# A change to a kernel

A Trainium2 kernel in raw Bass for eight cores. Each change is traced through the code before it is run; then its result is given, and at the end why.

## The inputs

From the reference program:

~~~python
kernel_name = 'mk_seq_postln_d1_jaxref_1024_44a54b'
def setup_inputs(seed: int = 0):
    np.random.seed(seed)
    _w = jnp.asarray
    def _L0_attn_setup():
        import jax, jax.numpy as jnp
        import numpy as np
        import math
        B, T, D = (4, 2048, 1024)
        H = 16
        HD = D // H
        LAT = 128
        ROPE = 32
        EPS = 1e-06
        def rms_norm(x, g):
            rms = jnp.sqrt(jnp.mean(x * x, axis=-1, keepdims=True) + EPS)
            return g * (x / rms)
        key = jax.random.key(seed)
        ks = jax.random.split(key, 7)
        s = lambda fan_in: 1.0 / math.sqrt(fan_in)
        x = jax.random.normal(ks[0], (B, T, D), dtype=jnp.float32)
        Wq = jax.random.normal(ks[1], (D, D), dtype=jnp.float32) * s(D)
        Wkv = jax.random.normal(ks[2], (D, LAT), dtype=jnp.float32) * s(D)
        Wk = jax.random.normal(ks[3], (LAT, H * ROPE), dtype=jnp.float32) * s(LAT)
        Wv = jax.random.normal(ks[4], (LAT, H * (HD - ROPE)), dtype=jnp.float32) * s(LAT)
        Wo = jax.random.normal(ks[5], (D, D), dtype=jnp.float32) * s(D)
        q_g = jnp.ones((HD,), dtype=jnp.float32)
        k_g = jnp.ones((ROPE,), dtype=jnp.float32)
        return {'x': x, 'Wq': Wq, 'Wkv': Wkv, 'Wk': Wk, 'Wv': Wv, 'Wo': Wo, 'q_g': q_g, 'k_g': k_g}
    _L0_attn_in = _L0_attn_setup()
    def _L0_ffn_setup():
        import jax, jax.numpy as jnp
        import numpy as np
        HIDDEN = 1024
        INNER = 4096
        def _weight_quant(w):
            scale = 1.0 / jnp.clip(jnp.mean(jnp.abs(w)), 1e-05)
            wq = jnp.clip(jnp.round(w * scale), -1.0, 1.0) / scale
            return w + jax.lax.stop_gradient(wq - w)
        def _act_quant(x):
            scale = 127.0 / jnp.clip(jnp.max(jnp.abs(x), axis=-1, keepdims=True), 1e-05)
            xq = jnp.clip(jnp.round(x * scale), -128.0, 127.0) / scale
            return x + jax.lax.stop_gradient(xq - x)
        def _bitlinear(x, w):
            return jnp.einsum('bsi,oi->bso', _act_quant(x), _weight_quant(w))
        key = jax.random.key(seed)
        k0, k1, k2, k3 = jax.random.split(key, 4)
        x = jax.random.normal(k0, (4, 2048, HIDDEN), dtype=jnp.float32)
        w_gate = jax.random.normal(k1, (INNER, HIDDEN), dtype=jnp.float32) / np.sqrt(HIDDEN)
        w_up = jax.random.normal(k2, (INNER, HIDDEN), dtype=jnp.float32) / np.sqrt(HIDDEN)
        w_down = jax.random.normal(k3, (HIDDEN, INNER), dtype=jnp.float32) / np.sqrt(INNER)
        return {'x': x, 'w_gate': w_gate, 'w_up': w_up, 'w_down': w_down}
    _L0_ffn_in = _L0_ffn_setup()
    _d = {
        "L0_attn_x": _L0_attn_in["x"],
        "L0_attn_Wq": _L0_attn_in["Wq"],
        "L0_attn_Wkv": _L0_attn_in["Wkv"],
        "L0_attn_Wk": _L0_attn_in["Wk"],
        "L0_attn_Wv": _L0_attn_in["Wv"],
        "L0_attn_Wo": _L0_attn_in["Wo"],
        "L0_attn_q_g": _L0_attn_in["q_g"],
        "L0_attn_k_g": _L0_attn_in["k_g"],
        "L0_ffn_w_gate": _L0_ffn_in["w_gate"],
        "L0_ffn_w_up": _L0_ffn_in["w_up"],
        "L0_ffn_w_down": _L0_ffn_in["w_down"],
    }
    _x0 = _d["L0_attn_x"]
    _d["L0_attn_x"] = jax.random.normal(jax.random.fold_in(jax.random.key(seed), 1), (4, 4096, 1024), dtype=_x0.dtype)
    del _x0
    return _d
~~~

## The kernel

This version passes the check below. Parts that the changes do not touch are left out, as marked.

~~~python
import numpy as np
import concourse.bass as bass
import concourse.mybir as mybir
from contextlib import ExitStack
from concourse.bass_utils import run_bass_kernel_spmd
F32 = mybir.dt.float32
BF16 = mybir.dt.bfloat16
FP8 = mybir.dt.float8e4
AF = mybir.ActivationFunctionType
ALU = mybir.AluOpType
AX = mybir.AxisListType.X
MAGIC = float(np.float32(1.5 * 2 ** 23))
T = 4096
D = 1024
OWN = 2048
INNER = 4096
class Ctr:
    __slots__ = ("h", "v")
    def __init__(self, h):
        self.h = h
        self.v = 0
class Prog:
    ENGS = ("tensor", "vector", "scalar", "gpsimd", "sync")
    def __init__(self):
        self.q = {e: [] for e in self.ENGS}
        self.past = {e: {} for e in self.ENGS}
    def op(self, eng, fn, after=(), inc=None, n=1):
        need = {}
        for tok in after:
            if tok is None:
                continue
            c, v = tok
            if v > self.past[eng].get(id(c), 0) and v > need.get(id(c), (c, 0))[1]:
                need[id(c)] = (c, v)
        for k, (c, v) in need.items():
            self.past[eng][k] = v
        mark = None
        if inc is not None:
            inc.v += n
            mark = (inc, inc.v)
# ... lines 41 to 44 left out
        def runner(ops):
            def run(e):
                for fn, waits, inc in ops:
                    for h, v in waits:
                        e.wait_ge(h, v)
                    if fn is None:
                        continue
                    inst = fn(e)
                    if inc is not None:
                        inst.then_inc(inc[0], inc[1])
            return run
# ... lines 56 to 59 left out
class Ring:
    def __init__(self, bufs):
        self.bufs = list(bufs)
        self.free = [None] * len(self.bufs)
        self.held = [False] * len(self.bufs)
        self.i = 0
    def add(self, buf, tok):
        self.bufs.append(buf)
        self.free.append(tok)
        self.held.append(False)
    def take(self):
        for _ in self.bufs:
            k = self.i % len(self.bufs)
            self.i += 1
            if not self.held[k]:
                self.held[k] = True
                return k
        raise RuntimeError("no buffer is free")
    def give(self, k, tok):
        self.held[k] = False
        self.free[k] = tok
def build_nc():
    nc = bass.Bass("TRN2", target_bir_lowering=False)
    dx = nc.dram_tensor("xt", [8, 128, 4096], F32, kind="ExternalInput").ap()
    dxo = nc.dram_tensor("xo", [OWN, D], F32, kind="ExternalInput").ap()
    dwq = nc.dram_tensor("wq", [128, 8192], F32, kind="ExternalInput").ap()
    dwkv = nc.dram_tensor("wkv", [128, 1024], F32, kind="ExternalInput").ap()
    dwk = nc.dram_tensor("wk", [128, 512], F32, kind="ExternalInput").ap()
    dwv = nc.dram_tensor("wv", [128, 512], F32, kind="ExternalInput").ap()
    dwo = nc.dram_tensor("woef", [128, 4096], F32, kind="ExternalInput").ap()
    dwf = nc.dram_tensor("wffn", [24, 128, 4096], F32, kind="ExternalInput").ap()
    dgc = nc.dram_tensor("gcol", [128, 2], F32, kind="ExternalInput").ap()
    dgr = nc.dram_tensor("grow", [128, 64], F32, kind="ExternalInput").ap()
    dhf = nc.dram_tensor("hflag", [128, 1], F32, kind="ExternalInput").ap()
    dy = nc.dram_tensor("y", [OWN, D], F32, kind="ExternalOutput").ap()
    sW = nc.dram_tensor("scr_w", [24, 128, 1024], F32, kind="Internal").ap()
    sx1 = nc.dram_tensor("scr_x1", [OWN, D], F32, kind="Internal").ap()
    sxq = nc.dram_tensor("scr_xq", [OWN, D], BF16, kind="Internal").ap()
    P = Prog()
    es = ExitStack()
    with es:
        sem = lambda n: Ctr(es.enter_context(nc.semaphore(n)))
        cT, cA, cV, cG = sem("cT"), sem("cA"), sem("cV"), sem("cG")
        def pe(fn, after=(), sig=False):
            return P.op("tensor", fn, after, cT if sig else None)
        def act(fn, after=()):
            return P.op("scalar", fn, after, cA)
        def dve(fn, after=()):
            return P.op("vector", fn, after, cV)
        def pool(fn, after=()):
            return P.op("gpsimd", fn, after, cG)
        def dma(eng, out, in_, s, after=()):
            return P.op(eng, lambda e: e.dma_start(out=out, in_=in_), after, s, 16)
        def xpose(out, in_, s, after=()):
            return P.op("sync", lambda e: e.dma_start_transpose(out=out, in_=in_), after, s, 16)
        sb = lambda name, shape, dt: es.enter_context(nc.sbuf_tensor(name, shape, dt))
        psb = lambda name, shape, dt: es.enter_context(nc.psum_tensor(name, shape, dt))
        tri = sb("tri", [128, 128], BF16)
        bd32 = sb("bd32", [128, 128], BF16)
        ones32 = sb("ones32", [128, 32], BF16)
        onesf = sb("onesf", [128, 128], F32)
        mhalf = sb("mhalf", [128, 1], F32)
        epsc = sb("epsc", [128, 1], F32)
        gcol = sb("gcol_sb", [128, 2], F32)
        grow = sb("grow_sb", [128, 64], F32)
        hflag = sb("hflag_sb", [128, 1], F32)
        gq = sb("gq", [128, 1], F32)
        negM = sb("negM", [128, 1], F32)
        wabs = sb("wabs", [128, 48], F32)
        wsum = sb("wsum", [128, 3], F32)
        swb = sb("swb", [128, 3], F32)
        wthr = sb("wthr", [128, 6], F32)
        swgu = sb("swgu", [128, 1], F32)
        xsA = sb("xsA", [128, 16], F32)
        xsT = sb("xsT", [128, 16], F32)
        xsC = sb("xsC", [128, 16], F32)
        st6 = sb("st6", [128, 2 * 12], F32)
        mv = sb("mv", [128, 2 * 4], F32)
# ... lines 138 to 145 left out
        R = sb("R", [128, 17408], F32)
        S = sb("S", [128, 8192], F32)
        rv = lambda a, n: R[:, a:a + n]
        h0 = [rv(0, 4096), rv(4096, 4096)]
        hE = rv(8192, 2048).bitcast(BF16)
        NW = 4
        wbuf4 = [rv(10240 + 1024 * k, 1024) for k in range(NW)]
        wbuf = [w.bitcast(FP8) for w in wbuf4]
        hm = [rv(14336 + 512 * k, 512) for k in range(2)]
        hq = [rv(15360 + 512 * k, 512).bitcast(BF16) for k in range(2)]
        tg = [rv(16384 + 512 * k, 512) for k in range(2)]
        NF, KEEP = 6, 2
        fw = [rv(2048 * k, 2048) for k in range(NF)]
        fq4 = [rv((12288, 12800, 16896)[k], 512) for k in range(3)]
        fq = [q.bitcast(FP8) for q in fq4]
        fb = rv(13312, 1024).bitcast(BF16)
        junk = rv(14336, 1024).bitcast(BF16)
        kvT = [rv(15360 + 256 * k, 256).bitcast(BF16) for k in range(2)]
        wkv = rv(15872, 512).bitcast(BF16)
        wk = rv(16384, 256).bitcast(BF16)
        wv = rv(16640, 256).bitcast(BF16)
        wq = S[:, 0:4096].bitcast(BF16)
        xt = [S[:, 4096:6144].bitcast(BF16), S[:, 6144:8192].bitcast(BF16)]
        xqT = [S[:, 1024 * k:1024 * k + 1024].bitcast(BF16) for k in range(2)]
        woef = S[:, 2048:4096].bitcast(BF16)
        r_t = [S[:, 4096:5120], sb("r_t1", [128, D], F32)[:]]
        n_t = S[:, 5120:6144]
        xq_t = S[:, 6144:6656].bitcast(BF16)
# ... lines 174 to 178 left out
        ab = lambda name, shape, dt: att.enter_context(nc.sbuf_tensor(name, shape, dt))
# ... lines 180 to 182 left out
        NPT = 3
        PT = [ab(f"PT{k}", [128, 2048], BF16) for k in range(NPT)]
        sq = [PT[0][:, 512 * k:512 * k + 512] for k in range(4)]
        lnb = [PT[1][:, 1024 * k:1024 * k + 1024].bitcast(F32) for k in range(2)]
        rsb = [PT[2][:, 1024 * k:1024 * k + 1024].bitcast(F32) for k in range(2)]
        qS, qW, qWo = sem("qS"), sem("qW"), sem("qWo")
        dma("sync", gcol[:], dgc, qS)
        dma("sync", grow[:], dgr, qS)
        t_small = dma("sync", hflag[:], dhf, qS)
        dma("gpsimd", wkv, dwkv, qW)
        dma("gpsimd", wk, dwk, qW)
        t_w = dma("gpsimd", wv, dwv, qW)
        pool(lambda e: e.memset(mhalf[:], -0.5))
        t_eps = pool(lambda e: e.memset(epsc[:], 1e-6))
        pool(lambda e: e.memset(onesf[:], 1.0))
        pool(lambda e: e.memset(ones32[:], 1.0))
        t = pool(lambda e: e.memset(tri[:], 1.0))
        pool(lambda e: e.affine_select(tri[:], tri[:], [[1, 128]], ALU.is_ge, 0.0,
                                       base=0, channel_multiplier=-1), [t])
        t = pool(lambda e: e.memset(bd32[:], 1.0))
        for j in range(4):
            t = pool(lambda e, j=j: e.affine_select(
                bd32[:, 32 * j:32 * j + 32], bd32[:, 32 * j:32 * j + 32], [[0, 32]],
                ALU.is_ge, 0.0, base=-32 * j, channel_multiplier=1), [t])
            t = pool(lambda e, j=j: e.affine_select(
                bd32[:, 32 * j:32 * j + 32], bd32[:, 32 * j:32 * j + 32], [[0, 32]],
                ALU.is_ge, 0.0, base=32 * j + 31, channel_multiplier=-1), [t])
        t_const = t
        t = dve(lambda e: e.scalar_tensor_tensor(gq[:], gcol[:, 0:1], 0.125, gcol[:, 1:2],
                                                 ALU.mult, ALU.mult), [t_small])
        t = dve(lambda e: e.tensor_mul(grow[:, 0:32], grow[:, 0:32], grow[:, 32:64]), [t_small])
        t = dve(lambda e: e.tensor_reduce(negM[:], grow[:, 0:32], AX, ALU.max,
                                          apply_absolute_value=True), [t])
        t_gq = dve(lambda e: e.tensor_scalar_mul(
            negM[:], negM[:], -1.01 * 0.125 * 8.0 * float(np.sqrt(32.0))), [t])
        qF = [sem(f"qF{k}") for k in range(NF)]
        qFo = [sem(f"qFo{k}") for k in range(3)]
        wring = Ring([w[:] for w in ps_w])
        def f0_items(wi):
            return ([("sum", wi, j) for j in range(16)]
                    + [("keep", wi, j) for j in range(16 - KEEP, 16)]
                    + [("quant", wi, j) for j in range(16 - KEEP)])
        fill = [it for wi in range(3) for it in f0_items(wi)]
        order = [("x", 0, 0), ("x", 0, 1)] + [("wq", q, 0) for q in range(4)]
        for c5 in range(8):
            n = (10, 5)[c5 % 2]
            order += fill[:n]
            fill = fill[n:]
        order += fill
        loads = [it for it in order if it[0] != "keep"]
        def src_of(it):
            kind, a, b = it
            if kind == "x":
                return dx[a][:, b * 2048:b * 2048 + 2048]
            if kind == "wq":
                return dwq[:, a * 2048:a * 2048 + 2048]
            return dwf[8 * a + b // 2][:, (b % 2) * 2048:(b % 2) * 2048 + 2048]
        t_x, t_wq = [None] * 8, None
        xt_free = [None, None]
        t_wready = [[] for _ in range(3)]
        slots = list(range(NF))
        slot_of, t_ld, s_free = {}, {}, [None] * NF
        t_fq = [None] * 3
        st = {"load": 0, "item": 0, "q": 0, "scl": None, "sum": [], "junk": None, "fb": None}
        outs = []
        def stream_prefetch():
            while st["load"] < len(loads) and slots:
                k = slots.pop(0)
                it = loads[st["load"]]
                t_ld[it] = dma("sync", fw[k], src_of(it), qF[k], [s_free[k]])
                slot_of[it] = k
                st["load"] += 1
        def stream_out(upto):
            while len(outs) > upto:
                outs.pop(0)()
        def stream_step():
            nonlocal t_wq
            if st["item"] >= len(order):
                return
            it = order[st["item"]]
            st["item"] += 1
            kind, a, b = it
            key = it if kind != "keep" else ("sum", a, b)
            stream_prefetch()
            k = slot_of[key]
            if kind == "x":
                xx = xt[a % 2][:, b * 2048:b * 2048 + 2048]
                t = dve(lambda e, k=k, xx=xx: e.tensor_copy(xx, fw[k]),
                        [t_ld[key], xt_free[a % 2]])
                t_x[a] = t
            elif kind == "wq":
                ww = wq[:, a * 2048:a * 2048 + 2048]
                t = t_wq = dve(lambda e, k=k, ww=ww: e.tensor_copy(ww, fw[k]), [t_ld[key]])
            elif kind == "sum":
                n = 16 * a + b
                if b % 3 == 0:
                    t = dve(lambda e, k=k, n=n: e.tensor_reduce(
                        wabs[:, n:n + 1], fw[k], AX, ALU.add, apply_absolute_value=True),
                        [t_ld[key]])
                else:
                    t = st["junk"] = act(lambda e, k=k, n=n: e.activation(
                        junk, fw[k], AF.Abs, accum_out=wabs[:, n:n + 1]),
                        [t_ld[key], st["junk"]])
                st["sum"].append(t)
                if b == 15:
                    t2 = dve(lambda e, a=a: e.tensor_reduce(
                        wsum[:, a:a + 1], wabs[:, 16 * a:16 * a + 16], AX, ALU.add), st["sum"])
                    w = wring.take()
                    t2 = pe(lambda e, w=w, a=a: e.matmul(
                        wring.bufs[w][:, 0:1], onesf[:], wsum[:, a:a + 1], start=True, stop=True),
                        [t2, wring.free[w], t_const], True)
                    t2 = dve(lambda e, w=w, a=a: e.tensor_scalar(
                        swb[:, a:a + 1], wring.bufs[w][:, 0:1], 1.0 / float(INNER * D), 1e-5,
                        ALU.mult, ALU.max), [t2])
                    wring.give(w, t2)
                    dve(lambda e, a=a: e.tensor_scalar_mul(
                        wthr[:, 2 * a:2 * a + 1], swb[:, a:a + 1], 0.5), [t2])
                    st["scl"] = dve(lambda e, a=a: e.tensor_scalar_mul(
                        wthr[:, 2 * a + 1:2 * a + 2], swb[:, a:a + 1], -0.5), [t2])
                    st["sum"] = []
            else:
                o = st["q"] % 3
                st["q"] += 1
                t = dve(lambda e, k=k, a=a: e.tensor_scalar(
                    fb, fw[k], wthr[:, 2 * a + 1:2 * a + 2], None, ALU.is_lt),
                    [t_ld[key], st["scl"], st["fb"]])
                t = st["fb"] = dve(lambda e, k=k, o=o, a=a: e.scalar_tensor_tensor(
                    fq[o], fw[k], wthr[:, 2 * a:2 * a + 1], fb,
                    ALU.is_gt, ALU.subtract, saturate=False), [t, t_fq[o]])
                def out(a=a, b=b, o=o, t=t):
                    t_fq[o] = dma("scalar", sW[8 * a + b // 2, :,
                                               (b % 2) * 512:(b % 2) * 512 + 512],
                                  fq4[o], qFo[o], [t])
                    t_wready[a].append(t_fq[o])
                stream_out(1)
                outs.append(out)
            if kind != "sum" or b < 16 - KEEP:
                s_free[k] = t
                slots.append(k)
            stream_prefetch()
        def stream_until(kind, a):
            while any(it[:2] == (kind, a) for it in order[st["item"]:]):
                stream_step()
        banks = Ring(sc4 + [ps_den[:], ps_pv[:]])
        def bank():
            k = banks.take()
            return k, banks.bufs[k]
        sq_free, n_sq = [None] * 4, [0]
        rs_free, n_rs = [None] * 2, [0]
        def squares(parts):
            res = []
            for (tt, pp) in parts:
                i = n_sq[0] % 4
                n_sq[0] += 1
                res.append((i, act(lambda e, i=i, pp=pp: e.activation(
                    sq[i], pp, AF.Square), [tt, sq_free[i]])))
            return res
        def inv_rms(t_sq, inv):
            b2, p2 = bank()
            for n, (i, tt) in enumerate(t_sq):
                t2 = pe(lambda e, i=i, n=n, p2=p2: e.matmul(
                    p2, bd32[:], sq[i], start=(n == 0), stop=(n == len(t_sq) - 1)),
                    [tt, banks.free[b2], t_const], n == len(t_sq) - 1)
            for i, tt in t_sq:
                sq_free[i] = t2
            k = n_rs[0] % 2
            n_rs[0] += 1
            t3 = act(lambda e, k=k, p2=p2: e.activation(
                lnb[k], p2, AF.Ln, bias=epsc[:, 0:1], scale=inv), [t2, t_eps])
            banks.give(b2, t3)
            t4 = act(lambda e, k=k: e.activation(rsb[k], lnb[k], AF.Exp, scale=-0.5),
# ... lines 354 to 357 left out
        def load_x(c5):
            t_x[c5] = dma("gpsimd", xt[c5 % 2], dx[c5], qXc[c5 % 2], [xt_free[c5 % 2]])
# ... lines 360 to 396 left out
        def keys_values(c5, hc):
            kb = kvT[c5 % 2]
            b1, p1 = bank()
            t1 = pe(lambda e: e.matmul(
                p1, wk[:, hc * 128:(hc + 1) * 128], kb, start=True, stop=True),
                [t_kv[c5], banks.free[b1]], True)
            t_sq = squares([(t1, p1)])
            b3, p3 = bank()
            t3 = t_last[c5] = pe(lambda e: e.matmul(
                p3, kb[:, hc * 128:(hc + 1) * 128], wv, start=True, stop=True),
                [banks.free[b3]], True)
            yield
            k, t4 = inv_rms(t_sq, 1.0 / 32.0)
# ... lines 410 to 422 left out
        for c5 in range(8):
            jobs = [queries(c5, gi) for gi in range(4)] if c5 % 2 == 0 else []
            jobs += [keys_values(c5, hc) for hc in range(4)]
            for n, job in enumerate(jobs):
                next(job)
                if old:
                    next(old)
                stream_step()
                if n % 4 == 1:
                    stream_step()
                if old:
                    next(old, None)
                old = job
                if n == len(jobs) - 2 and c5 < 7:
                    latent(c5 + 1)
                if c5 < 6 and n == (4 if c5 % 2 == 0 else 0):
                    if c5 % 2 == 0:
                        load_x(c5 + 2)
                    elif c5 > 0:
                        load_x(c5 + 2)
        next(old)
        next(old, None)
        t_khat, t_v, t_q = ends["k"], ends["v"], ends["q"]
        t_proj = [t_khat, t_v, t_q, (cT, cT.v), (cA, cA.v)]
        t_wo = dma("gpsimd", woef, dwo, qWo, t_proj)
        PSr = ps_sc.rearrange("p (j n) -> p j n", j=4)
        PTr = [p.rearrange("p (j n) -> p j n", j=4) for p in PT]
        pt_free = [list(t_proj) for _ in range(NPT)]
        sc_free = [list(t_proj) for _ in range(2)]
        den_free = pv_free = t_proj
        qXo, qX1s, qXqs = [sem("qXo0"), sem("qXo1")], sem("qX1s"), sem("qXqs")
        t_xo = [None] * 16
        t_x1s = [None] * 16
        t_xqs = [None] * 16
        t_outc = [None] * 4
        r_free = [list(t_proj), []]
        wo_pend = []
        ln_stores = []
        def layernorm_stats(src, p):
            tt = []
            for hh in range(2):
                tt.append(dve(lambda e, hh=hh: e.bn_stats(
                    st6[:, 12 * p + 6 * hh:12 * p + 6 * hh + 6], src[hh][0]), [src[hh][1]]))
            t1 = dve(lambda e: e.bn_aggr(mv[:, 4 * p:4 * p + 2], st6[:, 12 * p:12 * p + 12]), tt)
            t2 = pool(lambda e: e.tensor_scalar(mv[:, 4 * p + 3:4 * p + 4],
                                                mv[:, 4 * p + 1:4 * p + 2], 1e-5, None,
                                                ALU.add), [t1])
            return pool(lambda e: e.tensor_tensor(mv[:, 4 * p + 2:4 * p + 3],
                                                  mv[:, 4 * p + 3:4 * p + 4], mhalf[:],
                                                  ALU.pow), [t2])
        def load_xo(ti):
            t_xo[ti] = dma("sync", r_t[ti % 2], dxo[ti * 128:ti * 128 + 128, :], qXo[ti % 2],
                           r_free[ti % 2])
        def wo_ln1(ti):
            i4 = ti % 4
            rt = r_t[ti % 2]
            state = {}
            def project(fh):
# ... lines 481 to 493 left out
            def norm1():
                t_rs = layernorm_stats([state[0], state[1]], 0)
                state["n"] = dve(lambda e: e.tensor_scalar(
                    rt, rt, mv[:, 0:1], mv[:, 2:3], ALU.subtract, ALU.mult), [t_rs])
            def quant():
                t = dve(lambda e: e.tensor_reduce(sm[:, 0:1], rt, AX, ALU.max,
                                                  apply_absolute_value=True), [state["n"]])
                t = dve(lambda e: e.tensor_scalar_max(xsA[:, ti:ti + 1], sm[:, 0:1], 1e-5), [t])
                t = dve(lambda e: e.reciprocal(sm[:, 1:2], xsA[:, ti:ti + 1]), [t])
                t = dve(lambda e: e.tensor_scalar_mul(sm[:, 2:3], sm[:, 1:2], 127.0), [t])
                t1 = dve(lambda e: e.tensor_scalar(n_t, rt, sm[:, 2:3], MAGIC,
                                                   ALU.mult, ALU.add), [t])
                t2 = dve(lambda e: e.tensor_scalar(xq_t, n_t, MAGIC, 127.0,
                                                   ALU.subtract, ALU.min),
                         [t1, t_xqs[ti - 1] if ti else None])
                state["q"] = t2
            def store():
                t_x1s[ti] = dma("sync", sx1[ti * 128:ti * 128 + 128, :], rt, qX1s, [state["n"]])
                t_xqs[ti] = dma("sync", sxq[ti * 128:ti * 128 + 128, :], xq_t, qXqs,
                                [state["q"]])
                r_free[ti % 2] = [t_x1s[ti]]
                if ti + 2 < 16:
                    load_xo(ti + 2)
                ln_done[0] = ti + 1
            return [lambda: project(0), lambda: project(1), norm1, quant, None, store]
        def wo_step(n):
            while wo_pend and n:
                n -= 1
                w = wo_pend.pop(0)
                if w:
                    w()
                if not wo_pend:
                    t_outc_free[0] = (cT, cT.v)
# ... lines 527 to 541 left out
        def den_mms(sc, stc, smax, pp, dep):
            for j in range(4):
                pe(lambda e, j=j: e.matmul(
                    ps_den[32 * j:32 * j + 32, stc:512], ones32[:],
                    PT[pp][:, j * 512 + stc:j * 512 + 512], start=(sc == 0),
                    stop=(sc == smax - 1), skip_group_check=True, tile_position=(0, 32 * j)),
                    dep + (den_free if sc == 0 else []) if j == 0 else [])
# ... lines 549 to 563 left out
        LAG = 2
# ... lines 565 to 568 left out
        def attention():
# ... lines 570 to 628 left out
            for bk in (ps_den[:], ps_pv[:]):
                wring.add(bk, (cV, cV.v))
            t_att_end.extend([(cT, cT.v), (cA, cA.v), (cV, cV.v), (cG, cG.v)])
            att.close()
            att_over[0] = True
            while wo_pend:
                wo_step(1)
                yield 3
        qWf = [sem(f"qWf{k}") for k in range(NW)]
        w_up = [s for io in range(8) for s in (io, 8 + io)]
        w_down = [16 + s for s in range(8)]
        wlist = (w_up + w_down) * 8
        t_wl = [None] * len(wlist)
        w_free = [[] for _ in range(NW)]
        nwl, nw = [0], [0]
        t_f0 = []
        qXt = [sem("qXt0"), sem("qXt1")]
        qX1 = [sem("qX1a"), sem("qX1b")]
        qY = [sem("qYa"), sem("qYb")]
        qH = [sem("qH0"), sem("qH1")]
        tg_free, hm_free, hq_free = [None] * 2, [None] * 2, [None] * 2
        xqT_free = [None, None]
        t_xqT = [None, None]
        t_xs = [None] * 8
        n_u, n_q = [0], [0]
        post = []
        def flush():
            while post:
                post.pop(0)()
        def load_w(upto):
            while nwl[0] < min(upto, len(wlist)):
                n = nwl[0]
                k = n % NW
                t_wl[n] = dma("sync", wbuf4[k], sW[wlist[n]], qWf[k], w_free[k])
                nwl[0] += 1
        class HSet:
            def __init__(self, h, e, sems):
                self.h = h
                self.hqT = [e, h[0][:, 0:2048].bitcast(BF16)]
                self.x1 = [h[1][:, 2048 + 1024 * i:3072 + 1024 * i] for i in range(2)]
                self.free = [[], []]
                self.x1_free = [[], []]
                self.e_free = []
        def prologue(u):
            k = u % 2
            for i in range(2):
                ti = 2 * u + i
                t_xqT[i] = xpose(
                    xqT[k][:, i * 1024:(i + 1) * 1024].rearrange("p (c n) -> p c n", c=8),
                    sxq[ti * 128:ti * 128 + 128, :], qXt[i],
                    [t_xqs[ti], xqT_free[k]] + t_f0 + t_proj)
            sl = slice(2 * u, 2 * u + 2)
            t = dve(lambda e: e.tensor_scalar_mul(xsC[:, sl], xsA[:, sl], 1.0 / 127.0), t_f0)
            t1 = dve(lambda e: e.tensor_scalar(xsT[:, sl], xsC[:, sl], swb[:, 0:1], 0.5,
                                               ALU.mult, ALU.mult), [t])
            t = dve(lambda e: e.tensor_mul(xsC[:, sl], xsC[:, sl], xsC[:, sl]), [t1])
            t_xs[u] = dve(lambda e: e.tensor_scalar(xsC[:, sl], xsC[:, sl], swgu[:, 0:1], None,
                                                    ALU.mult), [t])
            t_in[u] = [t_xqT[0], t_xqT[1]]
        t_in = [None] * 9
        def try_prologue(u):
            if u < 8 and t_in[u] is None and ln_done[0] >= 2 * u + 2:
                prologue(u)
            return u < 8 and t_in[u] is not None
        def up(u, hs, between=()):
            t_am = []
            between = list(between)
            for io in range(8):
                load_w(nw[0] + NW)
                if io == 1:
                    put_stores()
                if io >= 4:
                    try_prologue(u + 1)
                kk = [nw[0] % NW, (nw[0] + 1) % NW]
                tw = [t_wl[nw[0]], t_wl[nw[0] + 1]]
                nw[0] += 2
                for i in range(2):
                    ti = 2 * u + i
                    res = []
                    for w in range(2):
                        b = wring.take()
                        for c in range(8):
                            t = pe(lambda e, c=c, b=b, kw=kk[w], i=i: e.matmul(
# ... lines 712 to 726 left out
                            def silu(k=k, b=b, tt=tt):
                                tg_free[k] = dve(
                                    lambda e: e.scalar_tensor_tensor(
                                        tg[k], tg[k], 1.0, wring.bufs[b], ALU.add, ALU.mult),
                                    [tt])
                                wring.give(b, tg_free[k])
# ... lines 733 to 736 left out
                    def rest(k=k, bu=bu, tu=tu, i=i, io=io):
                        hh = hs.h[i][:, io * 512:io * 512 + 512]
                        x1f = hs.x1_free[io // 2 - 2] if i == 1 and io >= 4 else []
                        t3 = dve(lambda e: e.tensor_mul(hh, tg[k], wring.bufs[bu]),
                                 [tg_free[k], tu] + hs.free[i] + x1f)
                        tg_free[k] = t3
                        wring.give(bu, t3)
                        p = 16 * (u % 2)
                        t_am.append(dve(lambda e: e.tensor_reduce(
                            am[:, p + 8 * i + io:p + 8 * i + io + 1], hh, AX, ALU.max,
                            apply_absolute_value=True), [t3]))
# ... lines 748 to 756 left out
        def quant_parts(u, hs, t_am):
            p = 16 * (u % 2)
            f = lambda c: fs[:, p + 2 * c:p + 2 * c + 2]
            sl = slice(2 * u, 2 * u + 2)
            out = {"T": [[None] * 4, [None] * 4]}
            def scales():
                t = dve(lambda e: e.tensor_reduce(
                    f(0), am[:, p:p + 16].rearrange("p (i n) -> p i n", i=2), AX, ALU.max), t_am)
                t = dve(lambda e: e.tensor_mul(f(1), f(0), xsC[:, sl]), [t])
                t = dve(lambda e: e.tensor_scalar_max(f(1), f(1), 1e-5), [t])
                t1 = dve(lambda e: e.reciprocal(f(2), f(1)), [t])
                out["r"] = dve(lambda e: e.scalar_tensor_tensor(
                    f(3), f(2), 127.0, xsC[:, sl], ALU.mult, ALU.mult), [t1])
                out["s"] = dve(lambda e: e.tensor_scalar(
                    f(4), f(1), swb[:, 2:3], 1.0 / 127.0, ALU.mult, ALU.mult), [t1])
            def part(q, i):
                kq = n_q[0] % 2
                n_q[0] += 1
                for hh in range(2):
                    cs = q * 1024 + hh * 512
                    t1 = pool(lambda e, cs=cs, hh=hh: e.tensor_scalar(
                        hm[hh], hs.h[i][:, cs:cs + 512], fs[:, p + 6 + i:p + 7 + i], MAGIC,
                        ALU.mult, ALU.add), [out["r"], hm_free[hh]])
                    t2 = dve(lambda e, kq=kq, hh=hh: e.tensor_scalar(
                        hq[kq][:, hh * 512:hh * 512 + 512], hm[hh], MAGIC, 127.0,
                        ALU.subtract, ALU.min), [t1, hq_free[kq]])
                    hm_free[hh] = t2
                hq_free[kq] = out["T"][i][q] = xpose(
                    hs.hqT[i][:, q * 1024:(q + 1) * 1024].rearrange("p (c n) -> p c n", c=8),
                    hq[kq], qH[kq], [t2, t1] + (hs.e_free if i == 0 else []))
                if q == 3:
                    hs.free[i] = [t1]
            parts = [lambda q=q, i=i: part(q, i) for q in range(4) for i in range(2)]
            first = parts[0]
            parts[0] = lambda: (scales(), first())
            return parts, out
        def x1_load(u, hs):
            ts = []
            for i in range(2):
                ti = 2 * u + i
                ts.append(dma("sync", hs.x1[i], sx1[ti * 128:ti * 128 + 128, :], qX1[i],
                              hs.free[1] + [t_x1s[ti]]))
            return ts
        def down(u, hs, out, between=()):
# ... lines 801 to 807 left out
            for fh in range(2):
                acc = [wring.take(), wring.take()]
                for kk in range(4):
# ... lines 811 to 819 left out
                    for i in range(2):
                        b = acc[i]
                        for c in range(8):
# ... lines 823 to 828 left out
                            if c % 4 == 3:
# ... lines 830 to 832 left out
                                    def evict(b=b, i=i, fh=fh, t=t):
                                        hf = hs.x1[i][:, fh * 512:fh * 512 + 512]
                                        t2 = dve(lambda e: e.scalar_tensor_tensor(
                                            hf, wring.bufs[b],
                                            fs[:, 16 * (u % 2) + 8 + i:16 * (u % 2) + 9 + i], hf,
                                            ALU.mult, ALU.add), [t, t_x1[i], out["s"]])
                                        wring.give(b, t2)
                                        t_r2[i][fh] = t2
                                    evict()
                                yield 4
                    w_free[kw] = [t]
            hs.free[0] = hs.free[0] + [t]
            hs.e_free = [t]
            in_down[0] = False
            def norm2(i):
                ti = 2 * u + i
                p = 1
                t_rs = layernorm_stats([(hs.x1[i][:, hh * 512:hh * 512 + 512], t_r2[i][hh])
                                        for hh in range(2)], p)
                t = dve(lambda e: e.tensor_scalar(
                    hs.x1[i], hs.x1[i], mv[:, 4 * p:4 * p + 1], mv[:, 4 * p + 2:4 * p + 3],
                    ALU.subtract, ALU.mult), [t_rs])
                def store():
                    ty = dma("sync", dy[ti * 128:ti * 128 + 128, :], hs.x1[i], qY[i], [t])
                    hs.x1_free[i] = [ty]
                    t_y.append(ty)
                later.append(store)
            norm2(0)
            yield 0
            norm2(1)
            yield 0
        def put_stores():
            while later:
                later.pop(0)()
        t_y = []
        later = []
        setA = HSet(h0, hE, None)
        def ffn():
            u = 0
            t_f0.extend(t_wready[0] + t_wready[1] + t_wready[2])
            t_f0.extend([(cV, cV.v), (cG, cG.v)])
            for k in range(NW):
                w_free[k] = list(t_f0)
            setA.free = [list(t_f0), list(t_f0)]
            setA.e_free = list(t_f0)
            tg_free[:] = hm_free[:] = [(cV, cV.v)] * 2
            hq_free[:] = [(cV, cV.v)] * 2
            t = dve(lambda e: e.scalar_tensor_tensor(swgu[:], swb[:, 0:1], 0.5, swb[:, 1:2],
                                                     ALU.mult, ALU.mult), t_f0)
            t_f0.append(t)
            load_w(NW)
            while u < 8 and not att_over[0]:
                while not try_prologue(u):
                    yield None
                t_am = yield from up(u, setA)
                parts, out = quant_parts(u, setA, t_am)
                for p in parts[:2]:
                    p()
                yield -16
                yield from down(u, setA, out, parts[2:])
                u += 1
            if u == 8:
                return
            hB = [sb("hB0", [128, 4096], F32), sb("hB1", [128, 4096], F32)]
            setB = HSet([hB[0][:], hB[1][:]], sb("hBE", [128, 4096], BF16)[:], None)
            setB.free = [list(t_att_end), list(t_att_end)]
            setB.e_free = list(t_att_end)
            wlist[nw[0]:] = w_up + (w_up + w_down) * (7 - u) + w_down
            sets = [setB, setA]
            last = None
            for v in range(u, 8):
                hs = sets[(v - u) % 2]
                while not try_prologue(v):
                    yield None
                between = []
                if last is not None:
                    between, out = quant_parts(last[0], last[1], last[2])
                t_am = yield from up(v, hs, between)
                if last is not None:
                    yield from down(last[0], last[1], out)
                last = (v, hs, t_am)
            parts, out = quant_parts(last[0], last[1], last[2])
            for p in parts[:2]:
                p()
            yield from down(last[0], last[1], out, parts[2:])
            put_stores()
        ffn_on = [False]
        ffn_it = [None]
        RATE = 7.0
        credit = 0.0
        n_part = 0
        for part in attention():
            n_part += 1
            if st["item"] < len(order):
                if n_part % 3 != 0 or n_part > 32:
                    stream_step()
                if st["item"] >= len(order):
                    stream_out(0)
            elif ffn_it[0] is None:
                ffn_it[0] = ffn()
                ffn_on[0] = True
            if ffn_it[0] is not None:
                credit += RATE / 2.0 * part
                while credit > 0:
                    y = next(ffn_it[0], None)
                    if y is None:
                        credit = 0.0
                        break
                    credit = credit - y if y >= 0 else y
        while st["item"] < len(order):
            stream_step()
        stream_out(0)
        if ffn_it[0] is None:
            ffn_it[0] = ffn()
        for _ in ffn_it[0]:
            pass
        P.op("sync", None, t_y)
        with nc.Block() as blk:
            P.replay(blk)
    return nc
_NC_CACHE = None
def _get_nc():
    global _NC_CACHE
    if _NC_CACHE is None:
        _NC_CACHE = build_nc()
    return _NC_CACHE
def kernel(L0_attn_x, L0_attn_Wq, L0_attn_Wkv, L0_attn_Wk, L0_attn_Wv, L0_attn_Wo,
           L0_attn_q_g, L0_attn_k_g, L0_ffn_w_gate, L0_ffn_w_up, L0_ffn_w_down):
# ... lines 961 to 974 left out
    gcol = np.ascontiguousarray(np.stack([np.tile(qg, 4), np.tile(kg, 4)], axis=1))
    grow = np.ascontiguousarray(np.tile(np.concatenate([qg, kg])[None, :], (128, 1)))
# ... lines 977 to 983 left out
    for core in range(8):
# ... lines 985 to 998 left out
    for core in range(8):
# ... lines 1000 to 1003 left out
~~~

## The check

Each version is built for the chip and then run in the instruction-level simulator with its race detector on. The run must end, and the outputs must be finite and agree with the reference within bounds. A version can fail by a data race, a semaphore race, a deadlock, NaN or inf, wrong values, a read of memory that it has not written, or a refusal by the build. The simulator fills memory that was never written with NaN and refuses most reads of bytes that still belong to an earlier tile.

## Change 1, to the kernel above

~~~diff
--- before.py
+++ after.py
@@ -6,6 +6,7 @@
 F32 = mybir.dt.float32
 BF16 = mybir.dt.bfloat16
 FP8 = mybir.dt.float8e4
+I8 = mybir.dt.int8
 AF = mybir.ActivationFunctionType
 ALU = mybir.AluOpType
 AX = mybir.AxisListType.X
@@ -117,18 +118,16 @@
         tri = sb("tri", [128, 128], BF16)
         bd32 = sb("bd32", [128, 128], BF16)
         ones32 = sb("ones32", [128, 32], BF16)
-        onesf = sb("onesf", [128, 128], F32)
         mhalf = sb("mhalf", [128, 1], F32)
         epsc = sb("epsc", [128, 1], F32)
         gcol = sb("gcol_sb", [128, 2], F32)
-        grow = sb("grow_sb", [128, 64], F32)
         hflag = sb("hflag_sb", [128, 1], F32)
         gq = sb("gq", [128, 1], F32)
         negM = sb("negM", [128, 1], F32)
         wabs = sb("wabs", [128, 48], F32)
         wsum = sb("wsum", [128, 3], F32)
         swb = sb("swb", [128, 3], F32)
-        wthr = sb("wthr", [128, 6], F32)
+        wscl = sb("wscl", [128, 3], F32)
         swgu = sb("swgu", [128, 1], F32)
         xsA = sb("xsA", [128, 16], F32)
         xsT = sb("xsT", [128, 16], F32)
@@ -154,16 +153,19 @@
         hm = [rv(14336 + 512 * k, 512) for k in range(2)]
         hq = [rv(15360 + 512 * k, 512).bitcast(BF16) for k in range(2)]
         tg = [rv(16384 + 512 * k, 512) for k in range(2)]
-        NF, KEEP = 6, 2
-        fw = [rv(2048 * k, 2048) for k in range(NF)]
-        fq4 = [rv((12288, 12800, 16896)[k], 512) for k in range(3)]
+        NF, KEEP = 7, 3
+        fw = [rv(2048 * k, 2048) for k in range(NF)] + [rv(14336, 2048)]
+        qb = sb("qb", [128, 2048], F32)
+        fq4 = [qb[:, 512 * k:512 * k + 512] for k in range(3)]
         fq = [q.bitcast(FP8) for q in fq4]
-        fb = rv(13312, 1024).bitcast(BF16)
+        fi = qb[:, 1536:2048].bitcast(I8)
         junk = rv(14336, 1024).bitcast(BF16)
         kvT = [rv(15360 + 256 * k, 256).bitcast(BF16) for k in range(2)]
         wkv = rv(15872, 512).bitcast(BF16)
         wk = rv(16384, 256).bitcast(BF16)
         wv = rv(16640, 256).bitcast(BF16)
+        onesf = rv(16896, 128)
+        grow = rv(17024, 64)
         wq = S[:, 0:4096].bitcast(BF16)
         xt = [S[:, 4096:6144].bitcast(BF16), S[:, 6144:8192].bitcast(BF16)]
         xqT = [S[:, 1024 * k:1024 * k + 1024].bitcast(BF16) for k in range(2)]
@@ -187,14 +189,14 @@
         rsb = [PT[2][:, 1024 * k:1024 * k + 1024].bitcast(F32) for k in range(2)]
         qS, qW, qWo = sem("qS"), sem("qW"), sem("qWo")
         dma("sync", gcol[:], dgc, qS)
-        dma("sync", grow[:], dgr, qS)
+        dma("sync", grow, dgr, qS)
         t_small = dma("sync", hflag[:], dhf, qS)
         dma("gpsimd", wkv, dwkv, qW)
         dma("gpsimd", wk, dwk, qW)
         t_w = dma("gpsimd", wv, dwv, qW)
         pool(lambda e: e.memset(mhalf[:], -0.5))
         t_eps = pool(lambda e: e.memset(epsc[:], 1e-6))
-        pool(lambda e: e.memset(onesf[:], 1.0))
+        pool(lambda e: e.memset(onesf, 1.0))
         pool(lambda e: e.memset(ones32[:], 1.0))
         t = pool(lambda e: e.memset(tri[:], 1.0))
         pool(lambda e: e.affine_select(tri[:], tri[:], [[1, 128]], ALU.is_ge, 0.0,
@@ -215,7 +217,7 @@
                                           apply_absolute_value=True), [t])
         t_gq = dve(lambda e: e.tensor_scalar_mul(
             negM[:], negM[:], -1.01 * 0.125 * 8.0 * float(np.sqrt(32.0))), [t])
-        qF = [sem(f"qF{k}") for k in range(NF)]
+        qF = [sem(f"qF{k}") for k in range(NF + 1)]
         qFo = [sem(f"qFo{k}") for k in range(3)]
         wring = Ring([w[:] for w in ps_w])
         def f0_items(wi):
@@ -225,11 +227,13 @@
         fill = [it for wi in range(3) for it in f0_items(wi)]
         order = [("x", 0, 0), ("x", 0, 1)] + [("wq", q, 0) for q in range(4)]
         for c5 in range(8):
-            n = (10, 5)[c5 % 2]
+            n = (7, 3)[c5 % 2]
             order += fill[:n]
             fill = fill[n:]
         order += fill
         loads = [it for it in order if it[0] != "keep"]
+        n_main = order.index(("quant", 2, 0))
+        n_mainl = loads.index(("quant", 2, 0))
         def src_of(it):
             kind, a, b = it
             if kind == "x":
@@ -240,21 +244,22 @@
         t_x, t_wq = [None] * 8, None
         xt_free = [None, None]
         t_wready = [[] for _ in range(3)]
-        slots = list(range(NF))
-        slot_of, t_ld, s_free = {}, {}, [None] * NF
+        slots, slots2 = list(range(NF)), [NF]
+        slot_of, t_ld, s_free = {}, {}, [None] * (NF + 1)
         t_fq = [None] * 3
-        st = {"load": 0, "item": 0, "q": 0, "scl": None, "sum": [], "junk": None, "fb": None}
-        outs = []
+        st = {"proj": False, "load": 0, "item": 0, "q": 0, "scl": None, "sum": [], "junk": None, "fi": None}
         def stream_prefetch():
-            while st["load"] < len(loads) and slots:
-                k = slots.pop(0)
+            while st["load"] < len(loads):
+                main = st["load"] < n_mainl
+                free = slots if main else slots2
+                if not free or not (main or st["proj"]):
+                    return
+                k = free.pop(0)
                 it = loads[st["load"]]
-                t_ld[it] = dma("sync", fw[k], src_of(it), qF[k], [s_free[k]])
+                t_ld[it] = dma("sync", fw[k], src_of(it), qF[k],
+                               [s_free[k]] + ([] if main else t_proj + [st["junk"]]))
                 slot_of[it] = k
                 st["load"] += 1
-        def stream_out(upto):
-            while len(outs) > upto:
-                outs.pop(0)()
         def stream_step():
             nonlocal t_wq
             if st["item"] >= len(order):
@@ -289,37 +294,34 @@
                         wsum[:, a:a + 1], wabs[:, 16 * a:16 * a + 16], AX, ALU.add), st["sum"])
                     w = wring.take()
                     t2 = pe(lambda e, w=w, a=a: e.matmul(
-                        wring.bufs[w][:, 0:1], onesf[:], wsum[:, a:a + 1], start=True, stop=True),
+                        wring.bufs[w][:, 0:1], onesf, wsum[:, a:a + 1], start=True, stop=True),
                         [t2, wring.free[w], t_const], True)
                     t2 = dve(lambda e, w=w, a=a: e.tensor_scalar(
                         swb[:, a:a + 1], wring.bufs[w][:, 0:1], 1.0 / float(INNER * D), 1e-5,
                         ALU.mult, ALU.max), [t2])
                     wring.give(w, t2)
-                    dve(lambda e, a=a: e.tensor_scalar_mul(
-                        wthr[:, 2 * a:2 * a + 1], swb[:, a:a + 1], 0.5), [t2])
-                    st["scl"] = dve(lambda e, a=a: e.tensor_scalar_mul(
-                        wthr[:, 2 * a + 1:2 * a + 2], swb[:, a:a + 1], -0.5), [t2])
+                    st["scl"] = dve(lambda e, a=a: e.reciprocal(
+                        wscl[:, a:a + 1], swb[:, a:a + 1]), [t2])
                     st["sum"] = []
             else:
                 o = st["q"] % 3
                 st["q"] += 1
                 t = dve(lambda e, k=k, a=a: e.tensor_scalar(
-                    fb, fw[k], wthr[:, 2 * a + 1:2 * a + 2], None, ALU.is_lt),
-                    [t_ld[key], st["scl"], st["fb"]])
-                t = st["fb"] = dve(lambda e, k=k, o=o, a=a: e.scalar_tensor_tensor(
-                    fq[o], fw[k], wthr[:, 2 * a:2 * a + 1], fb,
-                    ALU.is_gt, ALU.subtract, saturate=False), [t, t_fq[o]])
-                def out(a=a, b=b, o=o, t=t):
-                    t_fq[o] = dma("scalar", sW[8 * a + b // 2, :,
-                                               (b % 2) * 512:(b % 2) * 512 + 512],
-                                  fq4[o], qFo[o], [t])
-                    t_wready[a].append(t_fq[o])
-                stream_out(1)
-                outs.append(out)
+                    fi, fw[k], wscl[:, a:a + 1], -1.0, ALU.mult, ALU.max),
+                    [t_ld[key], st["scl"], st["fi"]])
+                t2 = st["fi"] = dve(lambda e, o=o: e.tensor_scalar(
+                    fq[o], fi, 1.0, None, ALU.min, saturate=False), [t, t_fq[o]])
             if kind != "sum" or b < 16 - KEEP:
                 s_free[k] = t
-                slots.append(k)
+                if k < NF and st["load"] < n_mainl:
+                    slots.append(k)
+                elif k in (4, NF):
+                    slots2.append(k)
             stream_prefetch()
+            if kind in ("keep", "quant"):
+                t_fq[o] = dma("sync", sW[8 * a + b // 2, :, (b % 2) * 512:(b % 2) * 512 + 512],
+                              fq4[o], qFo[o], [t2])
+                t_wready[a].append(t_fq[o])
         def stream_until(kind, a):
             while any(it[:2] == (kind, a) for it in order[st["item"]:]):
                 stream_step()
@@ -427,8 +429,7 @@
                 next(job)
                 if old:
                     next(old)
-                stream_step()
-                if n % 4 == 1:
+                if n % 5 != 4:
                     stream_step()
                 if old:
                     next(old, None)
@@ -444,6 +445,7 @@
         next(old, None)
         t_khat, t_v, t_q = ends["k"], ends["v"], ends["q"]
         t_proj = [t_khat, t_v, t_q, (cT, cT.v), (cA, cA.v)]
+        st["proj"] = True
         t_wo = dma("gpsimd", woef, dwo, qWo, t_proj)
         PSr = ps_sc.rearrange("p (j n) -> p j n", j=4)
         PTr = [p.rearrange("p (j n) -> p j n", j=4) for p in PT]
@@ -659,7 +661,10 @@
             while nwl[0] < min(upto, len(wlist)):
                 n = nwl[0]
                 k = n % NW
-                t_wl[n] = dma("sync", wbuf4[k], sW[wlist[n]], qWf[k], w_free[k])
+                while wlist[n] >= 16 and st["item"] < len(order):
+                    stream_step()
+                t_wl[n] = dma("sync", wbuf4[k], sW[wlist[n]], qWf[k],
+                              w_free[k] + t_wready[wlist[n] // 8])
                 nwl[0] += 1
         class HSet:
             def __init__(self, h, e, sems):
@@ -676,7 +681,7 @@
                 t_xqT[i] = xpose(
                     xqT[k][:, i * 1024:(i + 1) * 1024].rearrange("p (c n) -> p c n", c=8),
                     sxq[ti * 128:ti * 128 + 128, :], qXt[i],
-                    [t_xqs[ti], xqT_free[k]] + t_f0 + t_proj)
+                    [t_xqs[ti], xqT_free[k]] + t_proj)
             sl = slice(2 * u, 2 * u + 2)
             t = dve(lambda e: e.tensor_scalar_mul(xsC[:, sl], xsA[:, sl], 1.0 / 127.0), t_f0)
             t1 = dve(lambda e: e.tensor_scalar(xsT[:, sl], xsC[:, sl], swb[:, 0:1], 0.5,
@@ -869,22 +874,22 @@
         setA = HSet(h0, hE, None)
         def ffn():
             u = 0
-            t_f0.extend(t_wready[0] + t_wready[1] + t_wready[2])
-            t_f0.extend([(cV, cV.v), (cG, cG.v)])
+            t_f0.extend([(cV, cV.v), (cG, cG.v), (cA, cA.v)])
             for k in range(NW):
                 w_free[k] = list(t_f0)
             setA.free = [list(t_f0), list(t_f0)]
-            setA.e_free = list(t_f0)
-            tg_free[:] = hm_free[:] = [(cV, cV.v)] * 2
-            hq_free[:] = [(cV, cV.v)] * 2
+            tg_free[:] = [(cV, cV.v)] * 2
             t = dve(lambda e: e.scalar_tensor_tensor(swgu[:], swb[:, 0:1], 0.5, swb[:, 1:2],
                                                      ALU.mult, ALU.mult), t_f0)
             t_f0.append(t)
-            load_w(NW)
             while u < 8 and not att_over[0]:
                 while not try_prologue(u):
                     yield None
+                load_w(NW)
                 t_am = yield from up(u, setA)
+                if u == 0:
+                    setA.e_free = [(cV, cV.v)]
+                    hm_free[:] = hq_free[:] = [(cV, cV.v)] * 2
                 parts, out = quant_parts(u, setA, t_am)
                 for p in parts[:2]:
                     p()
@@ -919,16 +924,13 @@
         ffn_on = [False]
         ffn_it = [None]
         RATE = 7.0
-        credit = 0.0
-        n_part = 0
+        credit = items = 0.0
         for part in attention():
-            n_part += 1
-            if st["item"] < len(order):
-                if n_part % 3 != 0 or n_part > 32:
-                    stream_step()
-                if st["item"] >= len(order):
-                    stream_out(0)
-            elif ffn_it[0] is None:
+            items += 0.2 if ffn_on[0] else 0.65
+            while items >= 1.0:
+                items -= 1.0
+                stream_step()
+            if st["item"] >= n_main and ffn_it[0] is None:
                 ffn_it[0] = ffn()
                 ffn_on[0] = True
             if ffn_it[0] is not None:
@@ -939,9 +941,6 @@
                         credit = 0.0
                         break
                     credit = credit - y if y >= 0 else y
-        while st["item"] < len(order):
-            stream_step()
-        stream_out(0)
         if ffn_it[0] is None:
             ffn_it[0] = ffn()
         for _ in ffn_it[0]:
~~~

### Trace

1. The diff, hunk by hunk.
 - Adds `I8`.
 - Drops the `onesf`, `grow` and `wthr` tensors; adds `wscl` [128,3].
 - `NF, KEEP = 7, 3`. `fw` has eight views: 0..6 at words 0..14336 of R, and `fw[7] = rv(14336, 2048)`. New `qb` [128,2048] F32 holds `fq4` and int8 `fi`; `fb` goes. `onesf` sits at 16896..17024, `grow` at 17024..17088.
 - DMA and memset of `grow` and `onesf` follow.
 - `qF` has 8 semaphores.
 - Fill counts change; `n_main`, `n_mainl` are new.
 - `slots2 = [7]`; prefetch splits into a main and a late part; `outs` goes.
 - Quantising becomes scale, int8, clamp; the store moves from the scalar to the sync queue.
 - Projection stepping uses `n % 5 != 4`; `st["proj"]` is set.
 - `load_w` streams on demand and waits `t_wready`.
 - `prologue` loses `t_f0` on its transposes.
 - `ffn` start tokens change; attention pacing changes; the tail stream loop goes.

2. `onesf` and `grow` in R. `tg[1]` is 16896..17408 and covers both. `grow` is read last by the `negM` reduce during setup. `onesf` is read last by the wi=2 matmul, and the DVE `tensor_scalar` into `swb` waits for that matmul. If `ffn()` starts at `item >= n_main`, `tg_free[:] = [(cV, cV.v)] * 2` lies after that DVE instruction. The `wv` view ends at 16896. The old `fq4[2]` at 16896 is gone, so nothing else lands there. Closed.

3. Space: `qb` adds 8192 bytes per partition; `onesf`, `grow` and `wthr` minus `wscl` give back 512, 256 and 12. The full total includes declarations that are left out, so it cannot be formed.

4. Quantising arithmetic. `fi = max(w * (1/s), -1)` is written as int8 and then `min(fi, 1)` goes to fp8. Weights scaled by their mean magnitude stay in single digits, inside int8. `fi` reuse waits `st["fi"]`, which is the second instruction, and that one waits `t` and `t_fq[o]`. The freed slot uses `t`, the only reader of `fw[k]`. The store of `fq[o]` waits `t2`. Both instructions are SBUF to SBUF on VectorE. Closed.

5. Could the stores on sync produce a cycle? Each sync wait names a token already emitted by Python before it, so every wait points backwards in emission order. No cycle arises from the printed lines.

6. Item counts. `order` has 6 + 3*(16+3+13) = 102 items. `n_main` = 6+32+32+16+3 = 89. `loads` omits the 9 keeps; `n_mainl` = 6+29+29+16 = 80. The projection loop steps 7 times on an even c5 and 4 on an odd one: 44. With the six head items the stream stands near item 50 when `st["proj"] = True` runs; the opening calls are in left-out lines. So the wi=2 sums (items 70..85) run after that point, during attention.

7. Main slots. First trip: prefetch issues loads 0..6 into slots 0..6. Slots held by sums 13..15 of wi=0 and wi=1 are released by their keep items, so by the wi=2 sums all seven circulate and the load pointer runs seven ahead of the processed item. Is `load < n_mainl` at each release? When `("sum",2,8)` is processed, outstanding loads are sums 9..14 of wi=2, and the pointer names `("sum",2,15)`, index 79 < 80. The slot goes back to `slots`, and the closing `stream_prefetch()` issues sum 15. The pointer is now 80.

8. The same `while` loop continues: `main` is False, `free = slots2 = [7]`, `st["proj"]` is True. It therefore issues `("quant",2,0)` into `fw[7]` right there, with waits `[s_free[7]] + t_proj + [st["junk"]]`. `s_free[7]` is None. `st["junk"]` is the token of the ACT instruction of sum 8 (8 % 3 = 2, an ACT item). Seven sums, 9..15, have not been emitted yet.

9. Does a later sum touch `fw[7]`? `junk = rv(14336, 1024).bitcast(BF16)` covers words 14336..15360, the first half of `fw[7]`, 14336..16384. Sums 10, 11, 13 and 14 have `b % 3 != 0`, so each runs `e.activation(junk, fw[k], AF.Abs, ...)`, writing all 2048 bf16 elements of `junk`. Their waits are `t_ld[key], st["junk"]`: their own source load and the previous junk write. Neither names the `qF[7]` semaphore.

10. Is there an indirect order? The source loads of sums 10..14 were issued earlier on sync than the `fw[7]` load, on other semaphores. The Trainium skill ("DMA: Bandwidth & Descriptors") says that DMAs, even on one queue, are ordered for data only by waiting on the completion semaphore. The first wait on `t_ld[("quant",2,0)]` is in the quant item itself, item 89. So ACT writes of sums 10, 11, 13, 14 and the DMA write of `fw[7]` have nothing between them. The wait on `st["junk"]` covers writes up to sum 8 only.

11. Consequence for values: if the DMA lands first, junk overwrites half of that weight slice before `fi` reads it, giving wrong ternary values for part of slice 16 of the weight list. The unordered writes are met before that.

12. Late slots otherwise. After the pointer reaches 80, releases of slots 4 and 7 go to `slots2`, and others drop out. `fw[4]` is `hE`'s region 8192..10240; its load waits `s_free[4]`. In `up(0)`, at io=7, `load_w(18)` reaches `wlist[16] = 16` and drains the stream. After `up`, `e_free`, `hm_free` and `hq_free` take the current `cV.v`, past all quant reads. That closes the hE/hm/hq overlap when `ffn` starts during attention.

13. `load_w(NW)` writes 10240..14336, the old `fw[5]` and `fw[6]`. `t_f0` carries cV, cG and cA after the last main item, and `t_wready` covers the DRAM rows. `prologue` writes words 0..2048 of S, formerly `wq`, under `t_proj`. Both are ordered.

14. Weighing: one fault stands, in the load of `("quant",2,0)` into `fw[7]`. It is issued about seven items before the ACT junk writes end and guarded only by the junk token of that moment. It follows from the emission order alone, whatever the pacing. The detector should report the DMA write of words 14336..16384 against an ACT write of `junk` as unordered; wrong values would only come later.

Verdict before the run: it fails with a data race (chance of passing: 6 in 100).

### Result

The version failed with a data race.

~~~text
RaceCondition: Single-core race (core 0)
WRITE(R) without proper synchronization with prior op WRITE(R) which is Activation instruction #315, but this WRITE is only synchronized with Activation instructions through #308. The current op is SDMA packets on HWDGE queue of SP (qSPDynamicHW) engines 0,1,2,3,4,5,6,7,8,9,10,11,12,13,14,15 (#126 on engine 0).
Prior Instruction I-12232 : ACT Activation out=[dt.bfloat16@R_set+28672:[[34816, 128], [1, 2048]], dt.float32@wabs_set+42:[[48, 128], [1, 1]]] in=[dt.float32@R_set+8192:[[17408, 128], [1, 2048]], 0, 1, 0] func=ActivationFunctionType.Abs  update:S[cA]++1
Current Instruction I-14632 :  SP DMACopy out=[dt.float32@R_set+14336:[[17408, 128], [1, 2048]]] in=[dt.float32@wffn_set+8388608:[[4096, 128], [1, 2048]]] queue=qSPDynamicHW mode=Copy oob_is_err=True cce_op=AluOpType.bypass single_packet=False ant_dge_precooked=True  update:S[qF7]+=16
~~~

## Trying a fix

Steps 8 and 9 found this fault. `wffn_set+8388608` into `R_set+14336` is `("quant",2,0)` in `fw[7]`; `wabs_set+42` marks sum 10, Activation #315, beyond the guarded #308. The gate must withhold late loads until `st["junk"]` names the last junk write.

~~~diff
--- before.py
+++ after.py
@@ -253,5 +253,5 @@
                 main = st["load"] < n_mainl
                 free = slots if main else slots2
-                if not free or not (main or st["proj"]):
+                if not free or not (main or (st["proj"] and st["item"] >= n_main)):
                     return
                 k = free.pop(0)
~~~

At item 89 every Abs item has been emitted, so `st["junk"]` is sum 14's token and orders all junk writes before the `fw[7]` load. `stream_prefetch()` at the start of each quant item still finds slot 7 or 4, and every wait points backwards. No space or count changes. The remaining risk is a second fault in the early feed-forward start or in the int8 rounding; the printed overlaps of `hE`, `hm` and `hq` look ordered. Chance of passing: 80 in 100.

The patched version passed the check.

The run confirms that the reported race is gone and no second fault shows in the simulator; it was not run on a chip. The patch cures the fault. It gives up overlap: late loads are also held until the third keep item begins, though the last junk write is sum 14's, and `fw[4]`, apart from `junk`, is gated too. "The gate must" is too strong: moving `junk` would also serve. "Each quant item still finds slot 7 or 4" holds for none of the `wi` 0 and 1 items, which use main slots. Nor does it hold for the late ones: the first two late loads are issued at the start of the third keep item, and each later one at the end of the quant item that frees its slot, so at the start of a late quant item its load is already issued.

## Why change 1 failed

A wait covers none of its counter's increments beyond those already counted in its token; the rule comes from `P.op` in the code. Before the change the six `fw` views ended at word 12288, so no streamed load touched `junk` at 14336. The skill pages give an engine's write and a DMA's write no order without a semaphore, so a chip could lose half of that weight slice (not run).

The trace in hindsight. The verdict before the run was right. Steps 7 to 10 decided it, and they hold. Step 11's wrong values were not reached, so that part is not run. The simulator pass of the patched version settles there the doubts about int8 quantising, sync cycles and the late reuse of R (steps 2, 4, 5, 12, 13), not for the chip. Step 6 leaned on left-out lines for where the stream stands, but the wi=2 sums begin at item 70 against about 50, so the margin is wide. Step 4 is false in calling `t` the only reader of `fw[k]`: a keep item's slot was also read by its sum item. That read is ordered all the same, since `t` waits for `st["scl"]`, which follows all the sums. The trace named no second fault.

To carry over. When a buffer is laid over scratch space and its load is issued by a prefetcher that runs ahead, find the item at which the load is emitted and check that the "last use" token held at that moment covers the final scratch use, write or read, not just the latest one emitted so far, or that every later scratch use waits for the last read of the loaded data.
